# A change to a kernel

A Trainium2 kernel in raw Bass. Each change is traced through the code before it is run; then its result is given, and at the end why.

## The inputs

From the reference program:

~~~python
kernel_name = 'mk_xattn_ffn_d1_seqx_r8_f8f17d'
~~~

The reference program's inputs, by name, type and shape:

~~~text
x: float32 [2, 256, 256]
ctx_512: float32 [2, 512, 64]
L0_xattn_Wq: float32 [2048, 256]
L0_xattn_w_kc_q: float32 [16, 128, 192]
L0_xattn_w_kc_kv: float32 [16, 128, 64]
L0_xattn_W_qr: float32 [16, 192, 64]
L0_xattn_W_kr: float32 [16, 64, 64]
L0_xattn_Wo: float32 [256, 2048]
L0_ffn_gate_weight: float32 [32, 256]
L0_ffn_e_score_correction_bias: float32 [32]
L0_ffn_w1: float32 [32, 128, 256]
L0_ffn_w3: float32 [32, 128, 256]
L0_ffn_w2: float32 [32, 256, 128]
L0_ffn_ws1: float32 [128, 256]
L0_ffn_ws3: float32 [128, 256]
L0_ffn_ws2: float32 [256, 128]
~~~

## The kernel

This version passes the check below. Parts that the changes do not touch are left out, as marked.

~~~python
from contextlib import ExitStack
import numpy as np
import concourse.bass as bass
from concourse import mybir
ALU = mybir.AluOpType
ACT = mybir.ActivationFunctionType
AX = mybir.AxisListType
F32 = mybir.dt.float32
F32R = mybir.dt.float32r
U32 = mybir.dt.uint32
BF16 = mybir.dt.bfloat16
P = 128
B, S, D = 2, 256, 256
L, DC = 512, 64
H, K, R, CQ = 16, 128, 64, 192
T = B * S
TT = T // P
ND = D // P
LC = L // P
HALF = CQ // 2
E, G, GE, TOPG, TOPK, I = 32, 4, 8, 2, 4, 128
SCALE = 2.5
EPS = 1e-5
HG = 4
NG = H // HG
NPG = HG // 2
NP = H // 2
NQT = 3
TAIL = 2 * HALF - P
REST = HALF - TAIL
WM = HG * (D + CQ)
WG = NPG * NQT * P + NPG * P
WN = HG * (DC + D)
WGRP = WM + WG + WN
TILES = H * B * (S // P)
TPG = TILES // NG
WE = 2 * ND * I + D
# ... lines 38 to 41 left out
NG_U = NU - DIR
XG, XS, YS, GS = 4, 4, 4, 4
NK = TT * TOPK
C_LT, C_ONE, C_IOTA, C_PAD, C_VAL, C_TS, C_TI, C_END = 0, P, P + E, P + E + BLK, P + 2 * E + BLK, P + 2 * E + BLK + NK, \
    P + 3 * E + BLK + NK, P + 4 * E + BLK + NK
C_OV, C_END = C_END, C_END + E
C_ST, C_EX, C_DG, C_END = C_END, C_END + E, C_END + 2 * E, C_END + 3 * E
CODE_TAKEN, CODE_EXPERT, CODE_OWN = 1 << 20, 8192, 4096
LOWEST, KILLED, GONE = -3.0e38, -3.1e38, 3.0e38
SPL_M = 3
GRPS = TILES // 4
QR, PR = 3, 4
# ... lines 54 to 60 stand in the diff
        def sem(name):
            return stack.enter_context(nc.semaphore(name))
        x_sb = sb("x_sb", [P, TT, D])
        xn = sb("xn", [P, TT, D])
        xnT = sb("xnT", [P, 2, ND, T], F32R)
        nmat = sb("nmat", [P, NP, D])
        rope = sb("rope", [P, NQT, 2, S])
        rtmp = sb("rtmp", [P, 4, T])
        kdup = sb("kdup", [P, 2, B * L], F32R)
        prob = sb("prob", [P, 3, L])
        pT = sb("pT", [P, PR, LC, S])
        ctmp = sb("ctmp", [P, 2, S])
        ctT = sb("ctT", [P, NP, T])
        kv = sb("kv", [P, B * LC, DC])
        kvr = sb("kvr", [P, B * LC, 2, DC])
        kvtab = sb("kvtab", [P, LC, 2, DC])
        ident = sb("ident", [P, P])
        iota = sb("iota", [P, E])
        gateT = sb("gateT", [P, ND, E])
# ... lines 80 to 89 left out
        g8 = sb("g8", [P, TT, G, 8])
# ... lines 91 to 124 left out
        def sb_early(name, shape, dt=F32):
            return early.enter_context(nc.sbuf_tensor(name, shape, dt))
        wring = sb_early("wring", [P, 2 * WGRP])
        msplit = sb_early("msplit", [P, SPL_M * 2 * WE], F32R)
        abuf = sb_early("abuf", [P, 2, 2 * NQT, T])
        roped = sb_early("roped", [P, NPG, NQT, T])
        qsp = sb_early("qsp", [P, QR, 2, T], F32R)
        gmat = sb_early("gmat", [P, NPG, NQT, P])
# ... lines 133 to 139 stand in the diff
        r_ps = bank[3:5]
        n_ps = (bank[2], bank[5])
        gsum_ps = bank[2][:, 0:E]
        o_ps = bank[0:2]
        lgT_ps = bank[7][:, 0:P]
        g_ps = bank[6][:, 0:P]
        sh_ps = bank[0:2]
        sy_ps = (bank[2], bank[5])
        rank_ps = bank[6][:, 0:TT * E]
        base_ps = bank[3][:, 0:E]
        incl_ps = bank[3][0:E, E:2 * E]
        eo_ps = bank[4][0:E, 0:E]
        cnt_ps = bank[7][0:E, 0:E]
        inv_ps = bank[7][0:BLK, 0:2 * NU]
        xt_ps = bank[3]
        hu_ps = bank[0:2]
        gt_ps = bank[6]
        acc_ps = (bank[4], bank[7])
        sw_ps = bank[7][0:BLK, D:D + 2 * DIR]
        yu_ps = (bank[2], bank[5])
        def half_of(g):
            return (g % 2) * WGRP
        def wq(g, i, dc):
            a = half_of(g) + i * (D + CQ) + dc * P
            return wring[:, a:a + P]
        def wkcq(g, i):
            a = half_of(g) + i * (D + CQ) + D
            return wring[:, a:a + CQ]
        def wqrT(g, j, k):
            a = half_of(g) + WM + (j * NQT + k) * P
            return wring[:, a:a + P]
        def wkrT(g, j):
            a = half_of(g) + WM + NPG * NQT * P + j * P
            return wring[:, a:a + P]
        def wkv(g, i):
            a = half_of(g) + WM + WG + i * DC
            return wring[:, a:a + DC]
        def woT(g, i):
            a = half_of(g) + WM + WG + HG * DC + i * D
            return wring[:, a:a + D]
        m_v = msplit[:, 0:2 * ND * NPG * NQT * P].rearrange("p (s d j k n) -> p s d j k n", s=2, d=ND, j=NPG, k=NQT)
        moe = kvtab[:, :, :, :].rearrange("p n a c -> p (n a c)")
        rt_flat = rtmp[:, :, :].rearrange("p a t -> p (a t)")
        w_shared = rt_flat[:, 0:WE]
        xT_f = kvr[:, :, :, :].rearrange("p n a c -> p (n a c)").rearrange("p (d t) -> p d t", d=ND)
        xraw_T = pT[:, :, :, :].rearrange("p r c s -> p (r c s)")[:, 0:ND * T].rearrange("p (d t) -> p d t", d=ND)
# ... lines 186 to 189 left out
        ones = xnT[:, :, :, :].rearrange("p a d t -> p (a d t)")
# ... lines 191 to 195 left out
        xg = rope[:, :, :, :].rearrange("p k a s -> p (k a) s")
        xTu = nmat[:, 0:XS, :].rearrange("p r (d q) -> p r d q", d=ND)
        yu = nmat[:, XS:XS + YS, :]
# ... lines 199 to 202 left out
        one_hot = kdup[:, :, :].rearrange("p a t -> p (a t)").rearrange("p (r i t) -> p r i t", r=2, i=2)
        yd = xnT[:, :, :, :].rearrange("p a d t -> p (a d t)").rearrange("p (r i a d) -> p r i a d", r=2, i=2, a=2)
        tokens = rt_flat[:, 2 * T:3 * T]
        w_both = ct_flat[:, 6 * T:6 * T + 2 * NK * DIR].rearrange("p (s i e) -> p s i e", s=2, e=DIR)
        y4 = ctT[:, :, :].rearrange("p n t -> p (n t)").rearrange("p (t k d) -> p t k d", t=TT, k=TOPK)
        iota_both = moe[:, C_OV:C_EX].rearrange("p (s e) -> p s e", s=2)
        iota_ex, diag_e = moe[:, C_EX:C_DG], moe[0:E, C_DG:C_END]
# ... lines 210 to 215 stand in the diff
            return ap.bitcast(F32)
        d_x = sem("d_x"); d_kv = sem("d_kv"); d_const = sem("d_const"); d_rope = sem("d_rope"); d_gate = sem("d_gate")
        d_wm = [[sem(f"d_wm{i}_{j}") for j in range(HG)] for i in range(2)]
        d_wg = [sem(f"d_wg{i}") for i in range(2)]
# ... lines 220 to 230 left out
        kT_mm = sem("kT_mm"); kT_hi = sem("kT_hi"); kT_lo = sem("kT_lo")
        wk_full = sem("wk_full"); wk_out = sem("wk_out"); m_lo = sem("m_lo")
        rope_a = sem("rope_a"); rope_p = sem("rope_p")
# ... lines 234 to 248 left out
        xt_mm = sem("xt_mm"); xt_ev = sem("xt_ev"); hu_mm = sem("hu_mm"); su_done = sem("su_done"); gu_done = sem("gu_done")
        gt_mm = sem("gt_mm"); gt_ev = sem("gt_ev"); yu_mm = sem("yu_mm"); yu_ev = sem("yu_ev")
        fill_in = sem("fill_in"); q_own = sem("q_own"); q_swap = sem("q_swap")
        d_iota = sem("d_iota"); w_one = sem("w_one"); sw_mm = sem("sw_mm"); sw_done = sem("sw_done")
# ... lines 253 to 259 stand in the diff
        ]
        def steps(t):
# ... lines 262 to 274 stand in the diff
        Q_DONE = [[max(use(g, kind, j) for kind in "ABC") + 1 for j in range(NPG)] for g in range(NG)]
        def await_out(eng, t):
            n, r = divmod(t, 4)
            k = len([i for i in range(r + 1) if i in BY_V])
            if r + 1 > k or n:
                eng.wait_ge(t_out, (4 - len(BY_V)) * n + r + 1 - k)
# ... lines 281 to 287 stand in the diff
            rest = [m_v[:, s, :, j, 2, :].rearrange("p d (a i n) -> p d a i n", a=2, i=2)[:, :, :, hd, :] for s in range(2)]
            return [(own[0], own[1], src[:, :, :, 0:TAIL]), (rest[0], rest[1], src[:, :, :, TAIL:HALF])]
        block = stack.enter_context(nc.Block())
        def rope_tile(eng, link, g, j, k, scratch):
            if g >= 1:
                eng.wait_ge(wk_full, use(g - 1, "RP"[j], 2) + 1)
            own, other = abuf[:, j, k, :], abuf[:, j, NQT + k, :]
            cos = rope[:, k, 0, :].unsqueeze(1).to_broadcast([P, B, S])
            sin = rope[:, k, 1, :].unsqueeze(1).to_broadcast([P, B, S])
            t0, t1 = rtmp[:, scratch, :], rtmp[:, scratch + 1, :]
            eng.tensor_tensor(t0.rearrange("p (b s) -> p b s", b=B), own.rearrange("p (b s) -> p b s", b=B), cos, ALU.mult)
            link(eng.tensor_tensor(t1.rearrange("p (b s) -> p b s", b=B), other.rearrange("p (b s) -> p b s", b=B), sin,
                                   ALU.mult))
            return eng.tensor_tensor(roped[:, j, k, :], t0, t1, ALU.add)
        def await_roped(eng, p, k):
            if (p, k) in BY_DVE:
                eng.wait_ge(rope_a, BY_DVE.index((p, k)) + 1)
            else:
                eng.wait_ge(rope_p, BY_POOL.index((p, k)) + 1)
        def await_ropes(eng):
            eng.wait_ge(rope_p, len(BY_POOL))
            if BY_DVE:
                eng.wait_ge(rope_a, len(BY_DVE))
        @block.sync
        def _(sp):
            sp.dma_start(x_sb[:, :, :], x).then_inc(d_x, 16)
            def load_group(g, part):
                if part[0] == "m":
                    a, n, s = int(part[1]) * (D + CQ), D + CQ, d_wm[g % 2][int(part[1])]
                else:
                    a, n, s = {"g": (WM, WG, d_wg[g % 2]), "n": (WM + WG, WN, d_wn[g % 2])}[part]
                sp.dma_start(wring[:, half_of(g) + a:half_of(g) + a + n], w_attn[g, :, a:a + n]).then_inc(s, 16)
            load_group(0, "m0")
            sp.dma_start(ident[:, :], ident_in).then_inc(d_const, 16)
            for i in range(1, HG):
                load_group(0, f"m{i}")
# ... lines 324 to 329 stand in the diff
                load_group(1, part)
            sp.dma_start(gateT[:, :, :], w_gate).then_inc(d_gate, 16)
            sp.dma_start(bias[:, :], gate_bias).then_inc(d_gate, 16)
            sp.dma_start(iota[:, :], iota_in).then_inc(d_gate, 16)
            sp.wait_ge(kv_roped, 1)
            sp.dma_start(moe[:, 0:C_END], moe_c).then_inc(d_moe, 16)
            for g in range(2, NG):
                sp.wait_ge(wk_full, N_DONE[g - 2])
                for part in ("m0", "m1", "m2", "m3", "g", "n"):
                    load_group(g, part)
            def load_expert(e):
                sp.dma_start(wall[:, e * WE:(e + 1) * WE], w_exp[e]).then_inc(d_ws, 16)
            held = 0
            for n, end in enumerate((WGRP, 2 * WGRP, 2 * WGRP + SPL_M * 2 * WE, 2 * WGRP + SPL_M * 2 * WE + 4 * NQT * T)):
                if n == 0:
                    sp.wait_ge(wk_full, N_DONE[NG - 2])
                elif n == 1:
                    sp.wait_ge(wk_full, N_DONE[NG - 1])
                elif n == 2:
                    sp.wait_ge(wk_full, max(*Q_DONE[NG - 1], N_DONE[NG - 1]))
                else:
                    await_ropes(sp)
# ... lines 352 to 354 left out
            sp.wait_ge(q_lo, NP)
            sp.dma_start(w_shared, w_sh).then_inc(d_sh, 16)
            while (held + 1) * WE <= 2 * WGRP + SPL_M * 2 * WE + 4 * NQT * T + NPG * NQT * T:
                load_expert(held)
                held += 1
            sp.wait_ge(s_mm, TILES)
            sp.dma_start(tokens, iota_t).then_inc(d_iota, 16)
# ... lines 362 to 364 left out
            for tt in range(TT):
                sp.wait_ge(x2_n, tt + 1)
                sp.dma_start(xn_dram[tt * P:(tt + 1) * P, :], xn[:, tt, :]).then_inc(d_xn[tt], 16)
            for j in range(NG_U // 2):
                sp.wait_ge(yu_ev, j + 1)
                r = 2 * j % YS
                sp.dma_start(y_dram[2 * j * P:(2 * j + 2) * P, :].rearrange("(r p) d -> p r d", r=2), yu[:, r:r + 2, :]) \
                  .then_inc(d_yu[j % (YS // 2)], 16)
            for tt in range(TT):
                sp.wait_ge(fin, tt + 1)
                sp.dma_start(out[tt * P:(tt + 1) * P, :], x_sb[:, tt, :]).then_inc(d_out, 16)
            sp.wait_ge(d_out, 16 * TT)
        @block.tensor
        def _(pe):
            def split3(out_ap, a_hi, a_lo, b_hi, b_lo, first, last):
                pe.matmul(out_ap, a_hi, b_hi, start=first, stop=False)
                pe.matmul(out_ap, a_hi, b_lo, start=False, stop=False)
                return pe.matmul(out_ap, a_lo, b_hi, start=False, stop=last)
            def fill(n):
                for _ in range(n):
# ... lines 385 to 410 stand in the diff
                if kind in "MGABCN":
                    u = use(g, kind, i)
                    bank_free(u)
# ... lines 414 to 431 stand in the diff
                    k = "ABC".index(kind)
                    if u == use(0, "A", 0):
                        first_turned(u)
# ... lines 435 to 441 stand in the diff
                    j = "RP".index(kind)
# ... lines 443 to 455 stand in the diff
                elif kind == "X":
                    pe.wait_ge(d_const, 16)
                    for tt in range(TT):
                        pe.wait_ge(ln_xn, tt + 1)
                        for dc in range(ND):
                            mm = pe.transpose(t_ps[dc][:, tt * P:(tt + 1) * P], xn[:, tt, dc * P:(dc + 1) * P], ident[:, :])
                    mm.then_inc(xT_mm, 1)
# ... lines 463 to 473 stand in the diff
                        mm = pe.matmul(o_ps[tt // 2][:, (tt % 2) * D:(tt % 2 + 1) * D], ctT[:, i, tt * P:(tt + 1) * P],
                                       nmat[:, i, :], start=(i == 0 and tt % 2 == 0), stop=(i == NP - 1 and tt % 2 == 1),
                                       skip_group_check=True)
                        if i == NP - 1 and tt % 2 == 1:
                            mm.then_inc(o_mm, 1)
                elif kind == "S":
                    for tt in range(TT):
                        pe.matmul(o_ps[tt // 2][:, (tt % 2) * D:(tt % 2 + 1) * D], ident[:, :], x_sb[:, tt, :],
                                  start=False, stop=False, skip_group_check=True)
            def scores(t):
                n, hh, st = t // 4, (t // 2) % 2, t % 2
                p, b = divmod(n, 2)
# ... lines 486 to 491 stand in the diff
                pe.matmul(s_ps[t % 3][:, :], q, kdup[:, 0, b * L:(b + 1) * L], start=True, stop=False)
                pe.matmul(s_ps[t % 3][:, :], q, kdup[:, 1, b * L:(b + 1) * L], start=False, stop=True) \
                  .then_inc(s_mm, 1)
            def transposes(t):
# ... lines 496 to 498 left out
                for lc in range(LC):
                    mm = pe.transpose(t_ps[t % 2][:, lc * P:(lc + 1) * P], probs[t % 4][:, lc * P:(lc + 1) * P],
                                      ident[:, :])
                mm.then_inc(t_mm, 1)
            def quotients(n):
                pe.wait_ge(s_wide, n + 1)
                for st in range(2):
                    mm = pe.transpose(pv_ps[:, S + st * P:S + (st + 1) * P], wide[:, n % 2, st, :], ident[:, :])
                mm.then_inc(r_mm, 1)
            def attend(n):
# ... lines 509 to 512 left out
                for lc in range(LC):
                    for hh in range(2):
                        mm = pe.matmul(pv_ps[hh * DC:(hh + 1) * DC, 0:S], kvr[:, b * LC + lc, 0, :],
                                       pT[:, (2 * n + hh) % PR, lc, :], start=(lc == 0), stop=(lc == LC - 1))
                        if lc == LC - 1:
                            mm.then_inc(pv_mm, 1)
            pe.wait_ge(fill_in, 1)
            for s in PROLOGUE:
# ... lines 521 to 646 left out
            pe.transpose(g_ps, lgT, ident[:, :]).then_inc(lg_mm, 1)
# ... lines 648 to 694 left out
            for j in range(NU // 2 + 3):
# ... lines 696 to 709 left out
                elif j - 3 >= NG_U // 2:
                    combine(j - 3 - NG_U // 2)
                if 2 <= j < NU // 2 + 1:
                    out_rows(j - 2)
        @block.scalar
        def _(act):
# ... lines 716 to 721 stand in the diff
                if kind == "M":
                    if g >= 1:
                        act.wait_ge(wk_full, Q_DONE[g - 1][i // 2])
                    parts = m_parts(u, i)
                    for dst, _, src in parts[:-1]:
                        act.copy(dst, src)
                    act.copy(parts[-1][0], parts[-1][2]).then_inc(wk_out, 1)
# ... lines 729 to 751 stand in the diff
                    act.wait_ge(xT_mm, 1)
                    for dc in range(ND):
                        act.copy(xnT[:, 0, dc, :], t_ps[dc][:, :]).then_inc(xT_hi, 1)
# ... lines 755 to 761 stand in the diff
                    act.wait_ge(t_mm, t - 3)
                act.activation(probs[t % 4], s_ps[t % 3][:, :], ACT.Exp, bias=nmax[:, t:t + 1],
                               accum_out=psum_e[:, t:t + 1]).then_inc(s_exp, 1)
            def prob_out(t):
                hb = t // 2
                act.wait_ge(t_mm, t + 1)
                if hb >= PR:
                    act.wait_ge(pv_mm, 2 * ((hb - PR) // 2) + 2)
                act.copy(pT[:, hb % PR, :, (t % 2) * P:(t % 2 + 1) * P],
                         t_ps[t % 2][:, :].rearrange("p (c q) -> p c q", c=LC)).then_inc(t_out, 1)
            def quotient_rows(n):
# ... lines 773 to 775 left out
                act.copy(ctmp[:, n % 2, :], pv_ps[:, S:2 * S]).then_inc(c_half, 1)
            for s in PROLOGUE:
# ... lines 778 to 796 left out
            for k in range(TT // 2):
                act.wait_ge(o_mm, k + 1)
                act.copy(x_sb[:, 2 * k:2 * k + 2, :].rearrange("p t d -> p (t d)"), o_ps[k][:, :]).then_inc(x1_done, 1)
            for k in range(TT // 2):
                act.wait_ge(y_mm, k + 1)
                act.copy(xraw_T[:, :, k * 2 * P:(k + 1) * 2 * P], r_ps[k][:, :].rearrange("p (d q) -> p d q", d=ND)).then_inc(y_fa, 1)
# ... lines 803 to 813 left out
            for k in range(TT // 2):
                act.wait_ge(n_mm, k + 1)
                act.copy(xT_f[:, :, k * 2 * P:(k + 1) * 2 * P], n_ps[k][:, :].rearrange("p (d q) -> p d q", d=ND)).then_inc(n_ev, 1)
# ... lines 817 to 824 left out
            def x_evict(j):
# ... lines 826 to 829 left out
                act.copy(xTu[:, r:r + 2, :, :].rearrange("p r d q -> p (r d q)"), xt_ps[:, :]).then_inc(xt_ev, 1)
            def gT_evict(j):
# ... lines 832 to 835 left out
                act.copy(gTu[:, r:r + 2, :].rearrange("p r n -> p (r n)"), gt_ps[:, 0:2 * P]).then_inc(gt_ev, 1)
# ... lines 837 to 862 left out
        def _(dve):
            links = [0]
            def link(ins):
                links[0] += 1
                ins.then_inc(chain_v, 1)
                dve.wait_ge(chain_v, links[0])
            def norm_rows(o, got, signal):
                dve.wait_ge(got, 1)
                link(dve.reciprocal(rstd[:, o:o + TT, 0], std[:, o:o + TT, 0]))
                for tt in range(TT):
                    dve.tensor_scalar(xn[:, tt, :], x_sb[:, tt, :], mv[:, o + tt, 0:1], rstd[:, o + tt, :],
                                      ALU.subtract, ALU.mult).then_inc(signal, 1)
# ... lines 875 to 880 left out
            dve.wait_ge(d_x, 16)
            for tt in range(TT):
                last = dve.bn_stats(stat[:, tt, :], x_sb[:, tt, :])
            link(last)
# ... lines 885 to 916 stand in the diff
                        dve.wait_ge(xT_hi, dc + 1)
                        dve.tensor_tensor(xnT[:, 1, dc, :], t_ps[dc][:, :], f(xnT[:, 0, dc, :]), ALU.subtract) \
                           .then_inc(xT_lo, 1)
# ... lines 920 to 926 stand in the diff
                dve.tensor_reduce(nmax[:, t:t + 1], s_ps[t % 3][:, :], AX.X, ALU.max, negate=True).then_inc(s_max, 1)
            def inverse(n):
                dve.wait_ge(s_exp, 4 * n + 4)
                dve.reciprocal(rsum[:, 4 * n:4 * n + 4], psum_e[:, 4 * n:4 * n + 4]).then_inc(s_inv, 1)
# ... lines 931 to 933 left out
                dve.tensor_copy(wide[:, n % 2, :, :].rearrange("p s (h d) -> p s h d", h=2),
                                rsum[:, 4 * n:4 * n + 4].rearrange("p (h s) -> p s h", h=2).unsqueeze(3).to_broadcast([P, 2, 2, DC])) \
                   .then_inc(s_wide, 1)
            def prob_out(t):
                hb = t // 2
                dve.wait_ge(t_mm, t + 1)
                if hb >= PR:
                    dve.wait_ge(pv_mm, 2 * ((hb - PR) // 2) + 2)
                dve.tensor_copy(pT[:, hb % PR, :, (t % 2) * P:(t % 2 + 1) * P],
                                t_ps[t % 2][:, :].rearrange("p (c q) -> p c q", c=LC)).then_inc(t_outv, 1)
            def ctx(n):
# ... lines 945 to 947 left out
                dve.tensor_tensor(ctT[:, p, b * S:(b + 1) * S], pv_ps[:, 0:S], ctmp[:, n % 2, :], ALU.mult).then_inc(c_sum, 1)
            for s in PROLOGUE:
# ... lines 950 to 971 left out
            dve.scalar_tensor_tensor(gateT[:, :, :], gsum_ps.unsqueeze(1).to_broadcast([P, ND, E]), -1.0 / D, gateT[:, :, :],
                                     ALU.mult, ALU.add).then_inc(gate_c, 1)
# ... lines 974 to 983 left out
            dve.scalar_tensor_tensor(shift[:, :, 0], mv[:, TT:2 * TT, 0], -1.0, rstd[:, TT:2 * TT, 0], ALU.mult, ALU.mult).then_inc(rs_done, 1)
# ... lines 985 to 987 left out
            dve.tensor_tensor(sfc[:, :, :], g_ps.rearrange("p (t e) -> p t e", t=TT), rstd[:, TT:2 * TT, :].to_broadcast([P, TT, E]),
                              ALU.mult).then_inc(lg_n, 1)
# ... lines 990 to 1030 left out
            def slots():
# ... lines 1032 to 1034 left out
                dve.tensor_scalar(over[0:E, 2, :], over[0:E, 1, :], -8388608.0, 0.0, ALU.add, ALU.max).then_inc(ov_done, 1)
# ... lines 1036 to 1040 left out
                dve.tensor_tensor(found[0:E, :], iota[0:E, :], incl_ps, ALU.is_ge).then_inc(cmp_done, 1)
# ... lines 1042 to 1047 left out
                dve.tensor_scalar(eo[0:E, :], eo_ps, float(E - 1), float(WE), ALU.min, ALU.mult).then_inc(eo_done, 1)
# ... lines 1049 to 1051 left out
                for tt in range(TT):
                    ks = slice(tt * TOPK, (tt + 1) * TOPK)
                    dve.tensor_tensor(hot_both[:, :, ks, :], iota_both.unsqueeze(2).to_broadcast([P, 2, TOPK, E]),
                                      key[:, :, ks].unsqueeze(3).to_broadcast([P, 2, TOPK, E]), ALU.is_equal).then_inc(hot_done, 1)
                link(dve.tensor_scalar(pickr[:, :], picki[:, :], BLK - 1, None, ALU.bitwise_and))
                for tt in range(TT):
                    ks = slice(tt * TOPK, (tt + 1) * TOPK)
                    dve.tensor_tensor(one_r[:, ks, :], iota_b.unsqueeze(1).to_broadcast([P, TOPK, BLK]),
                                      pickr[:, ks].unsqueeze(2).to_broadcast([P, TOPK, BLK]), ALU.is_equal).then_inc(r_done, 1)
# ... lines 1061 to 1073 left out
            def weight_ones():
                tw = topw[:, 1, :, :].rearrange("p t k -> p (t k)")
                dve.tensor_tensor(w_both, hot_both[:, :, :, NG_U:NU],
                                  tw.unsqueeze(1).unsqueeze(3).to_broadcast([P, 2, NK, DIR]), ALU.mult).then_inc(w_one, 1)
# ... lines 1078 to 1090 left out
            def weighted_rows(p):
# ... lines 1092 to 1096 left out
                for i in range(2):
                    last = dve.scalar_tensor_tensor(yd[:, p % 2, i, 1, :], yu_ps[j % 2][:, i * D:(i + 1) * D], wslot[:, 2 * p + i:2 * p + i + 1],
# ... lines 1099 to 1106 left out
            def tables():
# ... lines 1108 to 1110 left out
                for n in range(2):
                    dve.scalar_tensor_tensor(idx[n * BLK:(n + 1) * BLK, :], inv_ps[:, n * NU:(n + 1) * NU], -1.0,
                                             empty[:, n * NU:(n + 1) * NU], ALU.add, ALU.add).then_inc(idx_done, 1)
            def gated(j):
# ... lines 1115 to 1117 left out
                dve.tensor_tensor(gu[:, :, :], hu_ps[j % 2][:, :].rearrange("p (r n) -> p r n", r=2)[:, :, I:2 * I], su[:, :, :],
                                  ALU.mult).then_inc(gu_done, 1)
# ... lines 1120 to 1132 left out
            dve.tensor_tensor(sh_g, sh_ps[1][:, :], sh_s, ALU.mult).then_inc(sh_gated, 1)
# ... lines 1134 to 1156 left out
            def add_sum(tt):
                dve.wait_ge(acc_end, tt // 2 + 1)
                return dve.tensor_tensor(x_sb[:, tt, :], acc_ps[tt // 2][:, (tt % 2) * D:(tt % 2 + 1) * D], x_sb[:, tt, :], ALU.add)
# ... lines 1160 to 1166 left out
            dve.scalar_tensor_tensor(x_sb[:, TT - 1, :], y4[:, TT - 1, TOPK - 1, :], topw[:, 0, TT - 1, TOPK - 1:TOPK], x_sb[:, TT - 1, :],
                                     ALU.mult, ALU.add).then_inc(fin, 1)
        @block.gpsimd
        def _(pool):
            links = [0]
            def link(ins):
                links[0] += 1
                ins.then_inc(chain_p, 1)
                pool.wait_ge(chain_p, links[0])
            pool.wait_ge(d_kv, 32)
            hd = DC // 2
            for b in range(B):
                rows = slice(b * LC, (b + 1) * LC)
                pool.tensor_tensor(kvr[:, rows, 0, :], kv[:, rows, :], kvtab[:, :, 0, :], ALU.mult)
                pool.tensor_tensor(kvr[:, rows, 1, 0:hd], kv[:, rows, hd:DC], kvtab[:, :, 1, 0:hd], ALU.mult)
                link(pool.tensor_tensor(kvr[:, rows, 1, hd:DC], kv[:, rows, 0:hd], kvtab[:, :, 1, hd:DC], ALU.mult))
            link(pool.tensor_tensor(kvr[:, :, 0, :], kvr[:, :, 0, :], kvr[:, :, 1, :], ALU.add))
            pool.tensor_copy(kvr[:, :, 1, :], kvr[:, :, 0, :]).then_inc(kv_roped, 1)
            def ropes(g, j):
                p = NPG * g + j
# ... lines 1187 to 1197 stand in the diff
            pool.wait_ge(d_moe, 16)
            pool.tensor_copy(lower_b[:, :], lower).then_inc(const_b, 1)
            def gather(u):
                if u >= XG:
                    pool.wait_ge(xt_mm, (u - XG) // 2 + 1)
                pool.indirect_dma_start(xg[:, u % XG, :], None, xn_dram, bass.IndirectOffsetOnAxis(idx[:, u:u + 1], 0)) \
                    .then_inc(d_xg[u % XG], 16)
            def collect(tt, k):
                i = tt * TOPK + k
                pool.indirect_dma_start(y4[:, tt, k, :], None, y_dram, bass.IndirectOffsetOnAxis(place[:, i:i + 1], 0)) \
# ... lines 1208 to 1230 left out
    return np.repeat(np.sin(f), 2, axis=-1), np.repeat(np.cos(f), 2, axis=-1)
# ... lines 1232 to 1235 left out
def kernel(x, ctx_512, L0_xattn_Wq, L0_xattn_w_kc_q, L0_xattn_w_kc_kv, L0_xattn_W_qr, L0_xattn_W_kr, L0_xattn_Wo,
# ... lines 1237 to 1245 left out
    w_attn = np.zeros((NG, P, WGRP), f32)
    wq = a(L0_xattn_Wq).reshape(NG, HG, K, D)
    wkcq = a(L0_xattn_w_kc_q).reshape(NG, HG, K, CQ)
    w_attn[:, :, 0:WM] = np.concatenate([wq, wkcq], axis=3).transpose(0, 2, 1, 3).reshape(NG, K, WM)
    wqr, wkr = a(L0_xattn_W_qr), a(L0_xattn_W_kr)
    rows = tile_rows()
    for g in range(NG):
        for j in range(NPG):
            for k in range(NQT):
                for i in range(2):
                    own = np.nonzero(rows[k][:, 0] == i)[0]
                    w_attn[g, i * R:(i + 1) * R, WM + (j * NQT + k) * P + own] = \
                        wqr[g * HG + 2 * j + i, rows[k][own, 1], :]
        for j in range(NPG):
            for i in range(2):
                col = WM + NPG * NQT * P + j * P + i * DC
                w_attn[g, i * R:(i + 1) * R, col:col + DC] = wkr[g * HG + 2 * j + i].T
    o = WM + WG
    w_attn[:, :, o:o + HG * DC] = a(L0_xattn_w_kc_kv).reshape(NG, HG, K, DC).transpose(0, 2, 1, 3).reshape(NG, K, HG * DC)
    w_attn[:, :, o + HG * DC:] = a(L0_xattn_Wo).T.reshape(NG, HG, K, D).transpose(0, 2, 1, 3).reshape(NG, K, HG * D)
    gate_l = c(a(L0_ffn_gate_weight).T.reshape(ND, P, E).transpose(1, 0, 2))
    bias_l = c(np.broadcast_to(a(L0_ffn_e_score_correction_bias), (P, E)))
    def expert(w1, w3, w2):
        up = np.stack([w.transpose(0, 2, 1).reshape(-1, ND, P, I) for w in (w1, w3)], 3)
        return np.concatenate([up.transpose(0, 2, 1, 3, 4).reshape(-1, P, 2 * ND * I), w2.transpose(0, 2, 1)], axis=2)
    w_exp = expert(a(L0_ffn_w1), a(L0_ffn_w3), a(L0_ffn_w2))
    w_sh = expert(a(L0_ffn_ws1)[None], a(L0_ffn_ws3)[None], a(L0_ffn_ws2)[None])[0]
    sin_q, cos_q = rope_tables(S, CQ)
    rope_q = np.zeros((P, NQT, 2, S), f32)
    for k in range(NQT):
# ... lines 1276 to 1281 stand in the diff
    ident = np.eye(P, dtype=f32)
    iota = c(np.broadcast_to(np.arange(E, dtype=f32), (P, E)))
    moe_c = np.zeros((P, C_END), f32)
    moe_c[:, C_LT:C_ONE] = np.triu(np.ones((P, P), f32), 1) + CODE_TAKEN * np.eye(P, dtype=f32)
    moe_c[:, C_ONE:C_IOTA] = 1.0
    moe_c[:, C_IOTA:C_PAD] = np.arange(BLK)
    row = np.arange(P)[:, None]
    moe_c[:, C_PAD:C_VAL] = 1 + (np.arange(NU) * P + row) % T
    tk = np.arange(NK)
    moe_c[:, C_VAL:C_TS] = (tk // TOPK) * P + row + 1
    moe_c[0:E, C_TS:C_TI] = np.triu(np.ones((E, E), f32), 1)
    moe_c[0:E, C_TI:C_OV] = np.triu(np.ones((E, E), f32))
    moe_c[:, C_OV:C_ST] = BLK * (1 + np.arange(E))
    moe_c[:, C_ST:C_EX] = CODE_TAKEN + CODE_OWN + CODE_EXPERT * np.arange(E)
    moe_c[:, C_EX:C_DG] = CODE_EXPERT * np.arange(E)
# ... lines 1297 to 1303 stand in the diff
    xn_dram = nc.dram_tensor("xn_rows", (T, D), F32, kind="Internal").ap()
    y_dram = nc.dram_tensor("y_rows", (NG_U * P, D), F32, kind="Internal").ap()
    out = nc.dram_tensor("out_rows", (T, D), F32, kind="ExternalOutput").ap()
    build(nc, *aps, xn_dram, y_dram, out)
    r = run_bass_kernel_spmd(nc, [{f"in_{n}": v for n, v in arrays.items()}], core_ids=[0])
    return r.results[0]["out_rows"].reshape(B, S, D)
~~~

## The check

Each version is built for the chip and then run in the instruction-level simulator with its race detector on. The run must end, and the outputs must be finite and agree with the reference within bounds. A version can fail by a data race, a semaphore race, a deadlock, NaN or inf, wrong values, a read of memory that it has not written, or a refusal by the build. The simulator fills memory that was never written with NaN and refuses most reads of bytes that still belong to an earlier tile. The race detector takes semaphore waits and drains, with what follows from them, as order. Queue order serves between TensorE's matmuls and transposes, except in the row-tile case below; on another engine it does not order a compute instruction's write after an earlier compute instruction's read, whatever the distance. It also counts as data races, when nothing orders them, two engines on one PSUM bank and 32-partition quadrant, reads included; two matmuls from different row tiles of one tiling mode into one bank and quadrant; and two Pool instructions in which different Q7 cores both read or both write the same 16 partitions, the cores being counted from each operand's start partition. A wait on an engine's compute instruction covers its earlier compute instructions. Most reads of SBUF or PSUM bytes last written under another tensor's name are refused, padding included.

## Change 1, to the kernel above

~~~diff
--- before.py
+++ after.py
@@ -54,7 +54,7 @@
 LOOK, ALAG, CLAG = 2, 5, 7
 PACE = 3
 BY_V = (1, 3)
-def build(nc, x, ctx_kv, w_attn, w_gate, gate_bias, w_exp, rope_q, rope_kv, ident_in, iota_in, w_sh, moe_c, iota_t, xn_dram, y_dram, out):
+def build(nc, x, ctx_kv, w_attn, w_gate, gate_bias, w_exp, rope_q, rope_x, rope_kv, ident_in, iota_in, w_sh, moe_c, iota_t, xn_dram, y_dram, out):
     with ExitStack() as stack:
         def sb(name, shape, dt=F32):
             return stack.enter_context(nc.sbuf_tensor(name, shape, dt))
@@ -133,7 +133,7 @@
         early.close()
         wall = sb("wall", [P, E * WE])
         bank = [stack.enter_context(nc.psum_tensor(f"bank{i}", [P, 512], F32)) for i in range(8)]
-        work = bank[0:2]
+        shared = bank[0:2]
         s_ps = bank[2:5]
         t_ps = bank[5:7]
         pv_ps = bank[7]
@@ -210,6 +210,7 @@
         lower, ones_e, iota_b = moe[:, C_LT:C_ONE], moe[:, C_ONE:C_IOTA], moe[:, C_IOTA:C_PAD]
         pad_row, val_row = moe[:, C_PAD:C_VAL], moe[:, C_VAL:C_TS]
         tri_s, tri_i = moe[0:E, C_TS:C_TI], moe[0:E, C_TI:C_OV]
+        rope_turn = pT[:, PR - 1, 0:2, :]
         probs = [prob[:, 0, :], prob[:, 1, :], prob[:, 2, :], xn[:, 0:2, :].rearrange("p t d -> p (t d)")]
         wide = xn[:, 2:4, :].rearrange("p t (s m) -> p t s m", s=2)
         def f(ap):
@@ -253,7 +254,7 @@
         acc_end = sem("acc_end"); oh_done = sem("oh_done"); yd_hi = sem("yd_hi"); acc_mm = sem("acc_mm")
         fin = sem("fin")
         PLAN = [
-            {2: "M0", 3: "M1", 4: "-P0 -P1 -P2 A0", 5: "-N0 -N1", 6: "B0", 7: "C0 G0", 8: "M2 M3", 9: "A1 G1", 10: "B1 R0 R1 R2", 11: "C1", 13: "N0", 15: "P0 P1 P2"},
+            {0: "-C1", 1: "-G1", 2: "M0", 3: "M1", 4: "A0", 5: "-P0 -P1 -P2", 6: "B0", 7: "C0 G0", 8: "M2 M3", 9: "A1 G1", 10: "B1 R0 R1 R2", 11: "C1", 13: "N0", 15: "P0 P1 P2"},
             {0: "-N1", 3: "M0 M1", 6: "A0 B0 M2", 7: "G0 M3 C0", 9: "z0 A1 B1", 10: "R0 R1 R2", 11: "C1", 12: "G1", 14: "P0 P1", 15: "P2 N0"},
             {1: "-N1", 2: "M0", 3: "M1", 6: "A0 B0", 7: "M2 C0", 8: "G0 M3", 10: "A1 B1", 11: "R0 R1 R2 C1", 13: "N0", 14: "G1", 15: "N1"},
             {0: "-P0 -P1 -P2", 2: "O0 O1 O2 O3", 8: "O4", 11: "S0", 15: "O5 O6"},
@@ -262,13 +263,21 @@
             g = t // TPG
             for s in PLAN[g].get(t % TPG, "").split():
                 yield (g, s[1], int(s[2])) if s[0] == "-" else (g + 1, s[0], int(s[1]))
-        PROLOGUE = [(0, s[0], int(s[1])) for s in "W6 M0 M1 W1 X0 E0 W3 A0 B0 x0 G0 C0 M2 W5 z0 M3 R0 K0 R1 R2 A1 B1 C1 G1".split()]
+        PROLOGUE = [(0, s[0], int(s[1])) for s in "W6 M0 M1 W1 X0 M2 E0 W1 A0 x0 B0 C0 z0 M3 G0 K0 R0 N0 N1 R1 R2 A1 B1".split()]
         SEQ = PROLOGUE + [s for t in range(TILES) for s in steps(t)]
         USED = [s for s in SEQ if s[1] in "MGABCN" or (s[1] in "RP" and s[2] == NQT - 1)]
         USE = {s: u for u, s in enumerate(USED)}
         BY_DVE = [(NPG * g + i, "xyz".index(kind)) for g, kind, i in SEQ if kind in "xyz"]
         BY_POOL = [(p, k) for p in range(NP) for k in range(NQT) if (p, k) not in BY_DVE]
-        TURNED = [s for s in USED if s[1] in "ABC"]
+        AHEAD = ((0, "A", 0), (0, "C", 0))
+        TURNED = [s for s in USED if s[1] in "ABC" and s not in AHEAD]
+        OWN_BANK = {(0, "M", 2): 2, (0, "M", 3): 3, (0, "C", 0): 4}
+        SHARED = [s for s in USED if s not in OWN_BANK]
+        def work(u):
+            s = USED[u]
+            return bank[OWN_BANK[s]] if s in OWN_BANK else shared[SHARED.index(s) % 2]
+        def out_count(u):
+            return len([s for s in USED[:u + 1] if s not in AHEAD])
         def use(g, kind, i):
             return USE[g, kind, i]
         N_DONE = [max(use(g, kind, i) for kind, i in (("N", 1), ("M", HG - 1), ("G", 1))) + 1 for g in range(NG)]
@@ -281,7 +290,7 @@
             if k or (n and BY_V):
                 eng.wait_ge(t_outv, len(BY_V) * n + k)
         def m_parts(u, i):
-            src = work[u % 2][:, 0:ND * CQ].rearrange("p (d a n) -> p d a n", d=ND, a=2)
+            src = work(u)[:, 0:ND * CQ].rearrange("p (d a n) -> p d a n", d=ND, a=2)
             j = i // 2
             hd = i % 2
             own = [m_v[:, s, :, j, hd, :].rearrange("p d (a n) -> p d a n", a=2) for s in range(2)]
@@ -324,6 +333,7 @@
             sp.dma_start(kv[:, :, :], ctx_kv).then_inc(d_kv, 16)
             sp.dma_start(kvtab[:, :, :, :], rope_kv).then_inc(d_kv, 16)
             sp.dma_start(rope[:, :, :, :], rope_q).then_inc(d_rope, 16)
+            sp.dma_start(rope_turn, rope_x).then_inc(d_rope, 16)
             load_group(0, "g")
             load_group(0, "n")
             for part in ("m0", "m1", "m2", "m3", "g", "n"):
@@ -385,26 +395,29 @@
                     pe.matmul(pv_ps[:, 0:S], prob[:, 0, 0:P], prob[:, 0, 0:S], start=True, stop=True)
             def first_turned(u):
                 m_hi, m_low = m_v[:, 0, :, 0, 0, :], m_v[:, 1, :, 0, 0, :]
-                pe.wait_ge(wk_out, use(0, "M", 1) + 1)
+                pe.wait_ge(wk_out, out_count(use(0, "M", 1)))
                 for dc in range(ND):
                     pe.wait_ge(xT_hi, dc + 1)
-                    pe.matmul(work[u % 2][:, :], m_hi[:, dc, :], xnT[:, 0, dc, :], start=(dc == 0), stop=False)
+                    pe.matmul(work(u)[:, :], m_hi[:, dc, :], xnT[:, 0, dc, :], start=(dc == 0), stop=False)
                 pe.wait_ge(m_lo, 2)
                 for dc in range(ND):
-                    pe.matmul(work[u % 2][:, :], m_low[:, dc, :], xnT[:, 0, dc, :], start=False, stop=False)
+                    pe.matmul(work(u)[:, :], m_low[:, dc, :], xnT[:, 0, dc, :], start=False, stop=False)
                 for dc in range(ND):
                     pe.wait_ge(xT_lo, dc + 1)
-                    mm = pe.matmul(work[u % 2][:, :], m_hi[:, dc, :], xnT[:, 1, dc, :], start=False, stop=(dc == ND - 1))
+                    mm = pe.matmul(work(u)[:, :], m_hi[:, dc, :], xnT[:, 1, dc, :], start=False, stop=(dc == ND - 1))
                 mm.then_inc(wk_full, 1)
             def bank_free(u):
-                if u >= 2:
-                    g, kind, i = USED[u - 2]
+                n = SHARED.index(USED[u]) if USED[u] in SHARED else 0
+                if n >= 2:
+                    g, kind, i = SHARED[n - 2]
                     if kind == "M":
                         pe.wait_ge(m_lo, HG * g + i + 1)
                     elif kind in "RP":
                         pe.wait_ge(q_lo, NPG * g + "RP".index(kind) + 1)
+                    elif (g, kind, i) in AHEAD:
+                        await_roped(pe, NPG * g + i, "ABC".index(kind))
                     else:
-                        pe.wait_ge(wk_out, u - 1)
+                        pe.wait_ge(wk_out, out_count(use(g, kind, i)))
                         if kind in "ABC":
                             pe.wait_ge(q_swap, TURNED.index((g, kind, i)) + 1)
             def step(g, kind, i):
@@ -414,18 +427,18 @@
                 if kind == "M":
                     pe.wait_ge(d_wm[g % 2][i], 16 * (g // 2 + 1))
                     for dc in range(ND):
-                        mm = pe.matmul(work[u % 2][:, dc * CQ:(dc + 1) * CQ], wq(g, i, dc), wkcq(g, i),
+                        mm = pe.matmul(work(u)[:, dc * CQ:(dc + 1) * CQ], wq(g, i, dc), wkcq(g, i),
                                        start=True, stop=True)
                     mm.then_inc(wk_full, 1)
                 elif kind == "G":
                     pe.wait_ge(d_wg[g % 2], 16 * (g // 2 + 1))
                     for k in range(NQT):
-                        mm = pe.matmul(work[u % 2][:, k * P:(k + 1) * P], wqrT(g, i, k), wkrT(g, i), start=True, stop=True)
+                        mm = pe.matmul(work(u)[:, k * P:(k + 1) * P], wqrT(g, i, k), wkrT(g, i), start=True, stop=True)
                     mm.then_inc(wk_full, 1)
                 elif kind == "N":
                     pe.wait_ge(d_wn[g % 2], 16 * (g // 2 + 1))
                     for k in range(2):
-                        mm = pe.matmul(work[u % 2][k * DC:(k + 1) * DC, 0:D], wkv(g, 2 * i + k), woT(g, 2 * i + k),
+                        mm = pe.matmul(work(u)[k * DC:(k + 1) * DC, 0:D], wkv(g, 2 * i + k), woT(g, 2 * i + k),
                                        start=True, stop=True)
                     mm.then_inc(wk_full, 1)
                 elif kind in "ABC":
@@ -435,7 +448,7 @@
                         return
                     pe.wait_ge(m_lo, HG * g + 2 * i + 2)
                     for dc in range(ND):
-                        mm = split3(work[u % 2][:, :], m_v[:, 0, dc, i, k, :], m_v[:, 1, dc, i, k, :],
+                        mm = split3(work(u)[:, :], m_v[:, 0, dc, i, k, :], m_v[:, 1, dc, i, k, :],
                                     xnT[:, 0, dc, :], xnT[:, 1, dc, :], dc == 0, dc == ND - 1)
                     mm.then_inc(wk_full, 1)
                 elif kind in "RP":
@@ -443,13 +456,13 @@
                     u = use(g, kind, 2)
                     if i == 0:
                         bank_free(u)
-                        pe.wait_ge(wk_out, use(g, "G", j) + 1)
+                        pe.wait_ge(wk_out, out_count(use(g, "G", j)))
                     await_roped(pe, NPG * g + j, i)
                     if i < 2:
-                        pe.matmul(work[u % 2][i * R:(i + 1) * R, :], gmat[:, j, i, i * R:(i + 1) * R], roped[:, j, i, :],
+                        pe.matmul(work(u)[i * R:(i + 1) * R, :], gmat[:, j, i, i * R:(i + 1) * R], roped[:, j, i, :],
                                   start=True, stop=False, skip_group_check=True)
                     else:
-                        pe.matmul(work[u % 2][:, :], gmat[:, j, i, :], roped[:, j, i, :],
+                        pe.matmul(work(u)[:, :], gmat[:, j, i, :], roped[:, j, i, :],
                                   start=False, stop=True, skip_group_check=True).then_inc(wk_full, 1)
                 elif kind == "W":
                     fill(i)
@@ -463,11 +476,11 @@
                 elif kind == "K":
                     pe.wait_ge(kv_roped, 1)
                     for n in range(B * LC):
-                        mm = pe.transpose(s_ps[n // LC][:, (n % LC) * P:(n % LC + 1) * P],
+                        mm = pe.transpose(t_ps[n // LC][:, (n % LC) * P:(n % LC + 1) * P],
                                           kvr[:, n, :, :].rearrange("p a c -> p (a c)"), ident[:, :])
                     mm.then_inc(kT_mm, 1)
                 elif kind == "O":
-                    pe.wait_ge(wk_out, len(USED))
+                    pe.wait_ge(wk_out, out_count(len(USED) - 1))
                     pe.wait_ge(q_lo, NP)
                     pe.wait_ge(c_sum, 2 * i + 2)
                     for tt in range(TT):
@@ -486,6 +499,7 @@
                 pe.wait_ge(q_lo, p + 1)
                 if t == 0:
                     pe.wait_ge(kT_lo, 2)
+                    pe.wait_ge(m_lo, HG)
                 if t >= 3:
                     pe.wait_ge(s_exp, t - 2)
                 q = qsp[:, p % QR, hh, b * S + st * P:b * S + (st + 1) * P]
@@ -716,6 +730,8 @@
             act.wait_ge(ln_mv, TT)
             act.activation(std[:, 0:TT, 0], mv[:, 0:TT, 1], ACT.Sqrt, bias=epsc[:, :]).then_inc(ln_std, 1)
             def step(g, kind, i):
+                if (g, kind, i) in AHEAD:
+                    return
                 if kind in "MGABCN":
                     u = use(g, kind, i)
                     act.wait_ge(wk_full, u + 1)
@@ -729,23 +745,23 @@
                 elif kind == "G":
                     if g >= 1:
                         act.wait_ge(wk_full, use(g - 1, "RP"[i], 2) + 1)
-                    act.copy(gmat[:, i, :, :].rearrange("p k n -> p (k n)"), work[u % 2][:, 0:NQT * P]).then_inc(wk_out, 1)
+                    act.copy(gmat[:, i, :, :].rearrange("p k n -> p (k n)"), work(u)[:, 0:NQT * P]).then_inc(wk_out, 1)
                 elif kind == "N":
-                    act.copy(nmat[:, NPG * g + i, :], work[u % 2][:, 0:D]).then_inc(wk_out, 1)
+                    act.copy(nmat[:, NPG * g + i, :], work(u)[:, 0:D]).then_inc(wk_out, 1)
                 elif kind in "ABC":
                     k = "ABC".index(kind)
                     if g >= 1:
                         await_roped(act, NPG * (g - 1) + i, k)
-                    act.copy(abuf[:, i, k, :], work[u % 2][:, :]).then_inc(q_own, 1)
-                    act.copy(abuf[0:TAIL, i, NQT + k, :], work[u % 2][TAIL:P, :]).then_inc(wk_out, 1)
+                    act.copy(abuf[:, i, k, :], work(u)[:, :]).then_inc(q_own, 1)
+                    act.copy(abuf[0:TAIL, i, NQT + k, :], work(u)[TAIL:P, :]).then_inc(wk_out, 1)
                 elif kind in "RP" and i == NQT - 1:
                     p = NPG * g + "RP".index(kind)
                     u = use(g, kind, i)
                     act.wait_ge(wk_full, u + 1)
                     if p >= QR:
                         act.wait_ge(s_mm, 8 * (p - QR + 1))
-                    act.copy(qsp[0:R, p % QR, 0, :], work[u % 2][0:R, :])
-                    act.copy(qsp[R:P, p % QR, 1, :], work[u % 2][R:P, :]).then_inc(wk_out, 1)
+                    act.copy(qsp[0:R, p % QR, 0, :], work(u)[0:R, :])
+                    act.copy(qsp[R:P, p % QR, 1, :], work(u)[R:P, :]).then_inc(wk_out, 1)
                 elif kind == "E":
                     act.activation(warm[:, 0:1], epsc[:, :], ACT.Exp)
                 elif kind == "X":
@@ -755,7 +771,7 @@
                 elif kind == "K":
                     act.wait_ge(kT_mm, 1)
                     for n in range(2):
-                        act.copy(kdup[:, 0, n * L:(n + 1) * L], s_ps[n][:, :]).then_inc(kT_hi, 1)
+                        act.copy(kdup[:, 0, n * L:(n + 1) * L], t_ps[n][:, :]).then_inc(kT_hi, 1)
             def exps(t):
                 act.wait_ge(s_max, t + 1)
                 if t >= 4:
@@ -885,32 +901,48 @@
             for tt in range(TT):
                 dve.bn_aggr(mv[:, tt, :], stat[:, tt, :]).then_inc(ln_mv, 1)
             norm_rows(0, ln_std, ln_xn)
+            def rope_banked(u, j, k):
+                rows = work(u)[:, :].rearrange("p (b s) -> p b s", b=B)
+                cos = rope[:, k, 0, :].unsqueeze(1).to_broadcast([P, B, S])
+                sin = rope_turn[:, k // 2, :].unsqueeze(1).to_broadcast([P, B, S])
+                t0, t1 = (rtmp[:, n, :].rearrange("p (b s) -> p b s", b=B) for n in range(2))
+                for a, b in ((slice(0, TAIL), slice(TAIL, P)), (slice(TAIL, P), slice(0, TAIL))):
+                    dve.tensor_tensor(t1[a], rows[b], sin[b], ALU.mult)
+                link(dve.tensor_tensor(t0, rows, cos, ALU.mult))
+                return dve.tensor_tensor(roped[:, j, k, :], rtmp[:, 0, :], rtmp[:, 1, :], ALU.add)
             def step(g, kind, i):
                 if kind == "M":
                     u = use(g, kind, i)
-                    dve.wait_ge(wk_out, u + 1)
+                    dve.wait_ge(wk_out, out_count(u))
                     for n, (hi, lo, src) in enumerate(m_parts(u, i)):
                         last = dve.tensor_tensor(lo, src, f(hi), ALU.subtract)
                     last.then_inc(m_lo, 1)
-                elif kind in "ABC":
+                elif kind in "ABC" and (g, kind, i) not in AHEAD:
                     k, n = "ABC".index(kind), TURNED.index((g, kind, i))
                     dve.wait_ge(q_own, n + 1)
                     if g >= 1:
                         await_roped(dve, NPG * (g - 1) + i, k)
-                    dve.tensor_copy(abuf[TAIL:P, i, NQT + k, :], work[use(g, kind, i) % 2][0:TAIL, :]).then_inc(q_swap, 1)
+                    dve.tensor_copy(abuf[TAIL:P, i, NQT + k, :], work(use(g, kind, i))[0:TAIL, :]).then_inc(q_swap, 1)
+                elif kind in "xyz" and (g, "ABC"["xyz".index(kind)], i) in AHEAD:
+                    k = "xyz".index(kind)
+                    u = use(g, "ABC"[k], i)
+                    dve.wait_ge(d_rope, 32)
+                    dve.wait_ge(wk_full, u + 1)
+                    rope_banked(u, i, k).then_inc(rope_a, 1)
+                    await_roped(dve, NPG * g + i, k)
                 elif kind in "xyz":
                     k = "xyz".index(kind)
-                    dve.wait_ge(d_rope, 16)
-                    dve.wait_ge(wk_out, use(g, "ABC"[k], i) + 1)
+                    dve.wait_ge(d_rope, 32)
+                    dve.wait_ge(wk_out, out_count(use(g, "ABC"[k], i)))
                     dve.wait_ge(q_swap, TURNED.index((g, "ABC"[k], i)) + 1)
                     rope_tile(dve, link, g, i, k, 0).then_inc(rope_a, 1)
                     await_roped(dve, NPG * g + i, k)
                 elif kind in "RP" and i == NQT - 1:
                     p = NPG * g + "RP".index(kind)
                     u = use(g, kind, i)
-                    dve.wait_ge(wk_out, u + 1)
-                    dve.tensor_tensor(qsp[R:P, p % QR, 0, :], work[u % 2][0:R, :], f(qsp[0:R, p % QR, 0, :]), ALU.subtract)
-                    dve.tensor_tensor(qsp[0:R, p % QR, 1, :], work[u % 2][R:P, :], f(qsp[R:P, p % QR, 1, :]), ALU.subtract) \
+                    dve.wait_ge(wk_out, out_count(u))
+                    dve.tensor_tensor(qsp[R:P, p % QR, 0, :], work(u)[0:R, :], f(qsp[0:R, p % QR, 0, :]), ALU.subtract)
+                    dve.tensor_tensor(qsp[0:R, p % QR, 1, :], work(u)[R:P, :], f(qsp[R:P, p % QR, 1, :]), ALU.subtract) \
                        .then_inc(q_lo, 1)
                 elif kind == "X":
                     for dc in range(ND):
@@ -920,7 +952,7 @@
                 elif kind == "K":
                     for n in range(2):
                         dve.wait_ge(kT_hi, n + 1)
-                        dve.tensor_tensor(kdup[:, 1, n * L:(n + 1) * L], s_ps[n][:, :], f(kdup[:, 0, n * L:(n + 1) * L]),
+                        dve.tensor_tensor(kdup[:, 1, n * L:(n + 1) * L], t_ps[n][:, :], f(kdup[:, 0, n * L:(n + 1) * L]),
                                           ALU.subtract).then_inc(kT_lo, 1)
             def row_max(t):
                 dve.wait_ge(s_mm, t + 1)
@@ -1187,11 +1219,11 @@
                 for k in range(NQT):
                     if (p, k) in BY_DVE:
                         continue
-                    pool.wait_ge(wk_out, use(g, "ABC"[k], j) + 1)
+                    pool.wait_ge(wk_out, out_count(use(g, "ABC"[k], j)))
                     pool.wait_ge(q_swap, TURNED.index((g, "ABC"[k], j)) + 1)
                     rope_tile(pool, link, g, j, k, 2).then_inc(rope_p, 1)
                     await_roped(pool, p, k)
-            pool.wait_ge(d_rope, 16)
+            pool.wait_ge(d_rope, 32)
             for g in range(NG):
                 for j in range(NPG):
                     ropes(g, j)
@@ -1276,6 +1308,7 @@
         col = rows[k][:, 1]
         rope_q[:, k, 0] = cos_q.T[col]
         rope_q[:, k, 1] = sin_q.T[col] * np.where(col < HALF, f32(-1), f32(1))[:, None]
+    rope_x = c(np.stack([np.roll(rope_q[:, k, 1], TAIL, axis=0) for k in (0, 2)], 1))
     sin_k, cos_k = rope_tables(L, DC)
     sign = np.where(np.arange(DC) < DC // 2, f32(-1), f32(1))
     rope_kv = c(np.stack([cos_k, sin_k * sign], 1).reshape(LC, P, 2, DC).transpose(1, 0, 2, 3).astype(f32))
@@ -1297,7 +1330,7 @@
     moe_c[0:E, C_DG:C_END] = np.diag(CODE_EXPERT // BLK * np.arange(E))
     nc = bacc.Bacc("TRN2", target_bir_lowering=False, num_devices=1)
     arrays = {"x": x_l, "ctx_kv": kv_l, "w_attn": w_attn, "w_gate": gate_l, "gate_bias": bias_l, "w_exp": c(w_exp),
-              "rope_q": rope_q, "rope_kv": rope_kv, "ident": ident, "iota": iota, "w_sh": c(w_sh), "moe_c": moe_c,
+              "rope_q": rope_q, "rope_x": rope_x, "rope_kv": rope_kv, "ident": ident, "iota": iota, "w_sh": c(w_sh), "moe_c": moe_c,
               "iota_t": c(np.broadcast_to(np.arange(T, dtype=f32), (P, T)))}
     aps = [nc.dram_tensor(f"in_{n}", v.shape, mybir.dt.from_np(v.dtype), kind="ExternalInput").ap()
            for n, v in arrays.items()]
~~~

### Trace

1. Hunks in order.
- Signature: a new input `rope_x`.
- `work` becomes `shared = bank[0:2]`.
- `rope_turn` is a view of `pT` slot 3, chunks 0 and 1.
- `PLAN[0]`: C1 and G1 of group 0 move to t = 0 and 1; "-N0 -N1" leaves; A0 of group 1 stays at 4; "-P0 -P1 -P2" moves to 5.
- `PROLOGUE` is reordered; M2 comes early, and N0 and N1 enter between R0 and R1.
- `AHEAD`, `OWN_BANK` (M2, M3, C0 on banks 2, 3, 4), `SHARED`, `work(u)` and `out_count(u)` are new, and `TURNED` now leaves out the `AHEAD` steps.
- `m_parts` uses `work(u)`.
- SP adds a DMA into `rope_turn` on `d_rope`.
- PE: `first_turned`, `bank_free`, M, G, N, ABC and RP move to `work(u)` and `out_count`; K moves from `s_ps` to `t_ps`; O waits `out_count`; `scores(0)` also waits `m_lo` 4.
- ACT skips `AHEAD` steps and K reads `t_ps`.
- DVE gets `rope_banked`, skips the swap for `AHEAD`, and waits `d_rope` 32.
- Pool waits `out_count` and `d_rope` 32.
- Host: `rope_x` is built by a roll and passed in.

2. Numbering by hand. `USED` takes M, G, A, B, C, N, and R or P only at index 2. For group 0 it is M0=0, M1=1, M2=2, A0=3, B0=4, C0=5, M3=6, G0=7, N0=8, N1=9, R=10, A1=11, B1=12, then C1=13 and G1=14 from `PLAN[0]`. `SHARED` drops M2, M3 and C0: M0=0, M1=1, A0=2, B0=3, G0=4, N0=5, N1=6, R=7, A1=8, B1=9, C1=10, G1=11. Even positions lie in bank 0 and odd ones in bank 1.

3. First trips on the PE queue. M0 and M1 take banks 0 and 1 with n < 2 and no bank wait. X0 writes `t_ps` (banks 5, 6). M2 takes bank 2: `n = ... else 0`, so no wait. Does anything else hold bank 2? The fills write `pv_ps`, bank 7, so bank 2 is untouched. ACT copies M2 after `wk_full` 3, and DVE subtracts after `wk_out` >= `out_count(2)` = 3. These agree.

4. A0 is in bank 0, n = 2, predecessor M0: `m_lo` 1. `first_turned` waits `wk_out` 2 (M0, M1), `xT_hi`, `m_lo` 2 and `xT_lo`. DVE's order is M0, M1, X0, M2, x0, so all of these are produced before DVE blocks on A0. B0 in bank 1 waits `m_lo` 2. C0 in bank 4 needs no predecessor. `wk_full` then reaches 6.

5. Is `rope_banked` correct? TAIL = 2*96 - 128 = 64. The product for t1 rows 0:64 reads bank rows 64:128 and sin rows 64:128; the roll by 64 makes `rope_x` row 64+p hold the sine of row p. The other half is symmetric. For k = 0 and 2, `k // 2` picks 0 and 1, matching the stack. Each product has one PSUM input and one SBUF input, so the rule of the Trainium skill's page "PSUM — Partial Sum Buffer", at most one tensor input from PSUM for VectorE, holds. `link` waits on the t0 product, and that wait covers the two earlier products, before the sum reads `rtmp`. Then `await_roped` closes the step before z0 reuses `rtmp`.

6. Who writes `rope_turn` before its read? The SP DMA on `d_rope`; `dve.wait_ge(d_rope, 32)` demands the full total of both DMAs, so neither one's partial increments can satisfy it. The later overwrite of `pT` slot 3 is at hb = 3, t = 6, far after the prologue.

7. M3 takes bank 3. G0 takes bank 0, n = 4, predecessor A0, which is in `AHEAD`: `await_roped(pe, 0, 0)` is `rope_a` >= 1, given by x0. No dependence of x0 on G0 exists. G0 raises `wk_full` to 8.

8. K0 writes banks 5 and 6. Had X0's readers finished there? `first_turned` waited `xT_hi` 2 and `xT_lo` 2, so both had. ACT and DVE read `t_ps` after `kT_mm` and `kT_hi`.

9. R0 comes next on PE. The branch reads `u = use(g, kind, 2)`, thus u = 10, and at i = 0 `bank_free(u)`. `SHARED.index` gives n = 7, so the predecessor is `SHARED[5]` = (0, "N", 0). It is neither M, nor R or P, nor in `AHEAD`, so the emitted wait is `pe.wait_ge(wk_out, out_count(use(g, kind, i)))`. `out_count(8)` counts `USED[:9]` = nine steps less A0 and C0 = 7.

10. Can `wk_out` be 7 there? Its increments before N0 are M0, M1, M2, B0, M3, G0 = 6. The seventh is the ACT copy of N0 into `nmat`, behind `act.wait_ge(wk_full, u + 1)` = 9. `wk_full` stands at 8 after G0; the ninth increment is N0's own matmul. In `PROLOGUE` the order is "G0 K0 R0 N0 N1 R1 R2", so PE issues that matmul only after R0's wait. PE waits for ACT, ACT waits for PE.

11. Could some other step supply the seventh increment? The later ones (N1, R2, A1's and B1's copies, then those of the main loop) stand behind N0 on ACT, each needing a larger `wk_full`. DVE and Pool never increment `wk_out`. `out_count` of G0, the other `wk_out` wait in R0, is 6 and would be met. TensorE's queue does not help: the Trainium skill's page "TensorE: Matmul & The Clock Gate" says its matmuls start and complete in program order, with only LDWEIGHTS pulled ahead. The cycle closes on every schedule.

12. Was this spacing safe before? The former prologue had "R0 K0 R1 R2" with no `USED` step in between, so the predecessor of R always stood ahead of R0. Elsewhere in the new `PLAN`, "R0 R1 R2" and "P0 P1" then "P2 N0" also keep used steps out of the span. Only group 0's R is split by N0 and N1. The same misplacement makes R0 and N0 share bank 1 while R is open, but the wait stops the run before that.

13. The remaining places, briefly. `scores(0)` waits `m_lo` 4, which protects banks 2 and 3 from M2 and M3 still being read. Bank 4 from C0 is reached at t = 2, after `q_lo` 1, which follows R2's wait on `roped` (0, 2). The `PLAN` move of P after C1 and G1 keeps their order. The bodies of the PE, ACT and DVE `PROLOGUE` loops are left out, but `USE` and the counts are built from the same order as the loops.

14. Weighing: no race or unwritten read turned up before R0. The wait for `wk_out` 7 with only 6 attainable is met on every schedule, in the prologue, before any score is computed. The forecast is a deadlock with PE at R0 and ACT at N0.

Verdict before the run: it deadlocks (chance of passing: 3 in 100).

### Result

The version deadlocked.

~~~text
DeadlockException: Deadlock detected!
simulate(): machine quiescent with 30 timeline(s) still parked — deadlock:
  core 0 I-247: parked on SemWait { wait: SyncWait { sync_type: semaphore, id: 160, ant_name: Some("wk_out"), wait_mode: sem_ge_imm, wait_value: Some(7), wait_reg: None }, receive_overhead_ns: 12 }
  core 0 I-2873: parked on SemWait { wait: SyncWait { sync_type: semaphore, id: 159, ant_name: Some("wk_full"), wait_mode: sem_ge_imm, wait_value: Some(9), wait_reg: None }, receive_overhead_ns: 8 }
[cut]
~~~

## Trying a fix

Steps 9 and 10 found it: I-247 on wk_out 7 fits PE at R0, and I-2873 on wk_full 9 fits ACT at N0; the rest is cut. The PROLOGUE order is the fault. N0 and N1 before R0 keep every number; no other printed span splits.

~~~diff
--- before.py
+++ after.py
@@ -264,5 +264,5 @@
             for s in PLAN[g].get(t % TPG, "").split():
                 yield (g, s[1], int(s[2])) if s[0] == "-" else (g + 1, s[0], int(s[1]))
-        PROLOGUE = [(0, s[0], int(s[1])) for s in "W6 M0 M1 W1 X0 M2 E0 W1 A0 x0 B0 C0 z0 M3 G0 K0 R0 N0 N1 R1 R2 A1 B1".split()]
+        PROLOGUE = [(0, s[0], int(s[1])) for s in "W6 M0 M1 W1 X0 M2 E0 W1 A0 x0 B0 C0 z0 M3 G0 K0 N0 N1 R0 R1 R2 A1 B1".split()]
         SEQ = PROLOGUE + [s for t in range(TILES) for s in steps(t)]
         USED = [s for s in SEQ if s[1] in "MGABCN" or (s[1] in "RP" and s[2] == NQT - 1)]
~~~

N0 waits only for B0's readers (wk_out 4, q_swap 1) and N1 for wk_out 6, all attainable. PE then issues N0 before R0 asks for wk_out 7. USED, SHARED and both counts keep their order, and bank 1 passes from N0 to R after the ACT copy. A later fault hidden by the deadlock, in the main loop with its left-out lines, remains the chief risk; the printed waits show none. Chance of passing: 85 in 100.

The patched version passed the check.

The pass confirms that the `PROLOGUE` order caused the deadlock; the patched version was not run on a chip. The patch cures the fault. It gives up N0 and N1 between R0 and R1, and R0 now stands behind N0's ACT copy. "R0 R1 R2 N0 N1" would do too by the code, not run. "N0 waits only for B0's readers" is false: it also waits `d_wn[0]` for 16.

## Why change 1 failed

A wait must not need, directly or through another engine, an increment that stands behind it in its own queue. The rule comes from the code: `bank_free(u)` runs at R0 but with R2's number, so a used step placed inside the span can become the predecessor that R0 waits for. Before the change N0 and N1 ran at `5: "-N0 -N1"`, well after R2. The Trainium skill's page on debugging hangs lists unsatisfiable semaphore waits as a cause, so a chip would hang too (not run).

The trace in hindsight. The trace's forecast of a deadlock was right, and steps 9 and 10 decided it. The second fault of step 12, N0 in bank 1 while R is open there, would need the wait to pass. In the patched version both still fall on bank 1, but N0 is written and copied out before R0 writes, so it is gone too. The failing run settles the cycle but not the doubts on `rope_banked`, `rope_turn` and K0's banks; there the passing run bears out steps 5, 6 and 8 in the simulator. The loop bodies in step 13 were left out.

To carry over. When steps are reordered and a bank is claimed at the first part of a multi-part step but numbered by its last, count the numbered steps placed in between. If the predecessor two positions back in that ring is one of them, the claim waits for work that the same queue issues later.
